# A change to a kernel

A Trainium2 kernel in raw Bass. Each change is traced through the code before it is run; then its result is given, and at the end why.

## The inputs

The reference program's inputs, by name, type and shape:

~~~text
x: float32 [12500, 256]
src: int32 [212500]
dst: int32 [212500]
edge_weight: float32 [212500]
L0_ffn_gamma: float32 [256]
L0_ffn_beta: float32 [256]
L0_ffn_Wr: float32 [256, 8]
L0_ffn_br: float32 [8]
L0_ffn_W1: float32 [8, 256, 512]
L0_ffn_b1: float32 [8, 512]
L0_ffn_W2: float32 [8, 512, 256]
L0_ffn_b2: float32 [8, 256]
~~~

## The kernel

This version passes the check below. Parts that the changes do not touch are left out, as marked.

~~~python
import numpy as np
import concourse.bass as bass
from concourse import mybir
from contextlib import ExitStack
F32 = mybir.dt.float32
F32R = mybir.dt.float32r
BF16 = mybir.dt.bfloat16
I32 = mybir.dt.int32
U32 = mybir.dt.uint32
ALU = mybir.AluOpType
ACT = mybir.ActivationFunctionType
AX = mybir.AxisListType
P = 128
N, D = 12500, 256
NEDGE = 212500
E, H = 8, 512
EPS = 1e-5
KD, KH = D // P, H // P
EROWS, ECOLS = 125, NEDGE // 125
EBLK = -(-ECOLS // P)
ELAST = ECOLS - (EBLK - 1) * P
EPARTS = ((0, 112), (112, EROWS))
EHALF = ((0, 7 * P), (7 * P, ECOLS))
HALF = 2
EARLY = 1
ROW0 = 9
PICK = 8
ROUNDS = -(-EBLK * EROWS // PICK)
G = 7
TILES = -(-N // P)
GROUPS = TILES // G
PARTS = ((0, 4), (4, G))
PAIRS = [(s, min(s + 2, G)) for s in range(0, G, 2)]
NP = len(PAIRS)
LAST = N - (TILES - 1) * P
PAIR = 2 * P
NPAIR = (2 * N - E) // PAIR + E
CAP = (TILES + 2) * P
SPARE = 2
TABLE = NPAIR + 7
SLOTS = E * CAP + SPARE * P
META = 4
ROW = D + META
OUT_ROWS = N + PAIR
SB = 4
PIECES = E * KD
ZB = 2
MB = 4
YB = 4
UN = 4
RZ = 3
TAIL = UN + NPAIR % UN
def wait_from(engine, sem, value):
    if not isinstance(value, int) or value > 0:
        engine.wait_ge(sem, value)
def used(g, q):
    return NP * g + max(q - 1, 0)
def wait_apart(engine, sem, value, apart):
    engine.wait_ge(sem, value)
    engine.sem_inc(apart, 1)
X_STEPS = 26
STATS_STEPS = 26
ROUTE_STEPS = 16
PLACE_STEPS = 10
def experts(nc, engine, tile_expert, i):
    _, numbers = nc.values_load_multi_w_load_instructions(
        tile_expert[0:1, bass.ds(UN * i, 8)], engines=(engine.engine,), min_val=0, max_val=E - 1,
        skip_runtime_bounds_check_because="the table is cut off at the last expert")
    return numbers
class Steps:
    def __init__(self, engine, sem, start):
        self.engine, self.sem, self.start, self.n = engine, sem, start, 0
# ... lines 73 to 75 left out
    def wait(self, apart=None):
# ... lines 77 to 79 left out
    def then(self, ins):
        self.did(ins)
        self.wait()
def build(nc, x, src, dst, edge_weight, gamma, beta, Wr, br, W1, b1, W2, b2, out):
    ctx = ExitStack()
    with ctx:
        def sb(name, shape, dt):
            return ctx.enter_context(nc.sbuf_tensor(name, shape, dt))
        def sem(name):
            return ctx.enter_context(nc.semaphore(name))
        slots = nc.dram_tensor("slots", [SLOTS, ROW], F32, kind="Internal").ap()
        b1_dram = nc.dram_tensor("b1_dram", [E, H], F32, kind="Internal").ap()
        w1 = sb("w1", [P, E, 2, KD, H], F32R)
        w1h, w1l = w1[:, :, 0, :, :], w1[:, :, 1, :, :]
        w2h = sb("w2h", [P, E, KH, D], F32R)
        w2l = sb("w2l", [P, E, KH, D], F32R)
# ... lines 96 to 98 left out
        before = sb("before", [P, P], BF16)
# ... lines 100 to 104 left out
        gam = sb("gam", [P, KD], F32)
        bet = sb("bet", [P, KD], F32)
        wr = sb("wr", [P, KD, E], F32)
        wrg = sb("wrg", [P, KD, E], F32)
        brb = sb("brb", [P, E], F32)
        lbias = sb("lbias", [P, E], F32)
        bet_e = sb("bet_e", [P, KD, E, E], F32)
        top = sb("top", [P, PICK], F32)
        pkey = sb("pkey", [P, PICK], F32)
        pw = sb("pw", [P, PICK], F32)
# ... lines 115 to 144 left out
        which = sb("which", [P, 2, G], F32)
# ... lines 146 to 171 left out
        b1T = sb("b1T", [P, E * KH], F32)
        def front(name, shape, dt):
            return front_ctx.enter_context(nc.sbuf_tensor(name, shape, dt))
        front_ctx = ExitStack()
        table = front("table", [P, KD, D], F32)
        b1row = front("b1row", [E, H], F32)
        XG = G * D
        arena_x = front("arena_x", [P, 3 * XG], F32)
        arena_z = front("arena_z", [P, RZ * G * ROW], F32)
        stage_more = front("stage_more", [P, H], F32)
        xg = [arena_x[:, b * XG:(b + 1) * XG].rearrange("p (s d) -> p s d", s=G) for b in range(2)]
        xn = arena_x[:, 2 * XG:3 * XG].rearrange("p (s d) -> p s d", s=G)
        stage = [arena_z[:, i * H:(i + 1) * H] for i in range(3)] + [stage_more[:, :]]
        scaled = [arena_z[:, 3 * H:4 * H], arena_x[:, 2 * XG + 4 * D:2 * XG + 4 * D + H]]
        betb = arena_z[:, 4 * H:4 * H + KD * P].rearrange("p (k m) -> p k m", k=KD)
        table_id = arena_x[:, XG:XG + KD * D].rearrange("p (k d) -> p k d", k=KD)
        newer = arena_x[:, XG + KD * D:XG + 2 * KD * D].bitcast(I32).rearrange("p (k d) -> p k d", k=KD)
# ... lines 189 to 191 left out
        ECT = EBLK * EROWS
# ... lines 193 to 218 left out
        psum = ctx.enter_context(nc.psum_tensor("psum", [P, 8, 512], F32))
        bank = [psum[:, i, :] for i in range(8)]
        s_const = sem("s_const")
        dve_passed = sem("dve_passed")
        pool_passed = sem("pool_passed")
        raw_in = [sem(f"raw_in{h}") for h in range(2)]
        small_in = sem("small_in")
# ... lines 226 to 237 left out
        hot_ready = sem("hot_ready")
        new_ready = sem("new_ready")
        table_ready = sem("table_ready")
        stage_in = [sem(f"stage_in{i}") for i in range(SB)]
        w_high = sem("w_high")
        w_product = sem("w_product")
        w_low = sem("w_low")
        w_read = sem("w_read")
        bias_added = sem("bias_added")
        bias_out = sem("bias_out")
        b1_in = sem("b1_in")
        b2_in = sem("b2_in")
        lbias_mm = sem("lbias_mm")
        lbias_ready = sem("lbias_ready")
        wrg_ready = sem("wrg_ready")
# ... lines 253 to 260 left out
        xT_mm = sem("xT_mm")
# ... lines 262 to 307 left out
        def _(sp):
# ... lines 309 to 311 left out
                sp.dma_start(gam[:, :], gamma.rearrange("(k p) -> p k", p=P)).then_inc(small_in, 16)
                sp.dma_start(bet[:, :], beta.rearrange("(k p) -> p k", p=P)).then_inc(small_in, 16)
            sp.dma_start(brb[:, :], br.rearrange("(a e) -> a e", a=1).to_broadcast([P, E])).then_inc(small_in, 16)
            sp.dma_start(b1row[:, :], b1).then_inc(small_in, 16)
            sp.wait_ge(block_turned, EBLK)
            def load_x(g, b, h, full=True):
                lo, hi = PARTS[h]
                if full or h == 0:
                    sp.dma_start(xg[b][:, lo:hi, :], x_tiled[:, bass.ds(g * G + lo, hi - lo), :]).then_inc(x_in[b][h], 16)
                else:
                    sp.dma_start(xg[b][:, lo:hi - 1, :], x_tiled[:, g * G + lo:g * G + hi - 1, :]).then_inc(x_in[b][h], 16)
                    sp.dma_start(xg[b][0:LAST, G - 1, :], x[(TILES - 1) * P:N, :]).then_inc(x_in[b][h], 16)
            def turn_over(g, b, load=True, full=True):
                for h, (lo, hi) in enumerate(PARTS):
                    sp.wait_ge(g_added, NP * g + (hi + 1) // 2)
                    sp.dma_start(out_tiled[:, bass.ds(g * G + lo, hi - lo), :], x1g[:, lo:hi, :]).then_inc(x1_out[h], 16)
                    if load:
                        load_x(g + 2, b, h, full)
            w1_pieces = W1.rearrange("(i u) (k p) h -> i u k p h", u=2, p=P)
            w2_pieces = W2.rearrange("(i u) (k p) d -> i u k p d", u=2, p=P)
            def load_w1(i, b):
                before = SB * i + b + 1 - SB
                wait_from(sp, w_read, before)
                wait_from(sp, w_product, before)
                sp.dma_start(stage[b], w1_pieces[bass.ds(i, 1), b // 2, b % 2, :, :].rearrange("a p h -> p (a h)")).then_inc(stage_in[b], 16)
            for b in range(SB):
                load_w1(0, b)
            for h in range(2):
                load_x(0, 0, h)
            with sp.Fori(1, E // 2) as i:
                for b in range(SB):
                    load_w1(i, b)
            def load_w2(i, b):
                sp.dma_start(stage[b].rearrange("p (k d) -> p k d", k=2),
                             w2_pieces[bass.ds(i, 1), b // 2, 2 * (b % 2):2 * (b % 2) + 2, :, :].rearrange("a k p d -> p (a k) d")).then_inc(stage_in[b], 16)
            for b in range(SB):
                sp.wait_ge(w_read, PIECES - SB + b + 1)
                sp.wait_ge(w_product, PIECES - SB + b + 1)
                load_w2(0, b)
            def more_w2(lo, hi):
                with sp.Fori(lo, hi) as i:
                    for b in range(SB):
                        sp.wait_ge(w_low, PIECES + SB * (i - 1) + b + 1)
                        load_w2(i, b)
            more_w2(1, HALF)
            sp.wait_ge(table_ready, 1)
            for h in range(2):
                load_x(1, 1, h)
            more_w2(HALF, E // 2)
            sp.wait_ge(bias_added, 1)
            sp.dma_start(b1_dram, b1row[:, :]).then_inc(bias_out, 16)
            for u in range(2):
                turn_over(u, u)
            sp.wait_ge(bias_out, 16)
            with nc.allow_non_contiguous_dma(reason="a column for each expert and block"):
                sp.dma_start(b1T[:, :], b1_dram.rearrange("e (k p) -> p (e k)", p=P)).then_inc(b1_in, 16)
            for g in range(2, GROUPS - 3):
                turn_over(g, g % 2)
            turn_over(GROUPS - 3, 1, full=False)
            turn_over(GROUPS - 2, 0, load=False)
            lo, hi = PARTS[1]
            sp.wait_ge(g_added, NP * GROUPS)
            sp.dma_start(out_tiled[:, (GROUPS - 1) * G:(GROUPS - 1) * G + lo, :], x1g[:, 0:lo, :]).then_inc(x1_out[0], 16)
            sp.dma_start(out_tiled[:, (GROUPS - 1) * G + lo:TILES - 1, :], x1g[:, lo:G - 1, :]).then_inc(x1_out[1], 16)
            sp.dma_start(out[(TILES - 1) * P:N, :], x1g[0:LAST, G - 1, :]).then_inc(x1_out[1], 16)
            sp.wait_ge(s_const, 4)
            sp.dma_start(out[N:OUT_ROWS, :].rearrange("(n p) d -> p n d", p=P), filler[:, :, 0:D]).then_inc(filled, 16)
            sp.dma_start(slots[E * CAP:SLOTS, :].rearrange("(n p) d -> p n d", p=P), filler[:, :, :]).then_inc(filled, 16)
            sp.wait_ge(tables_ready, 1)
# ... lines 381 to 386 left out
            sp.wait_ge(filled, 16 * (E + 2))
            for b in range(RZ):
                sp.wait_ge(sent[b], 16 * 2 * G * len(range(b, GROUPS, RZ)))
            def pair_row(i, u):
                return sp.value_load(tile_i[0:1, 1, bass.ds(UN * i + u, 1)], min_val=0, max_val=SLOTS - PAIR)
            def load_z(r, u):
                sp.dma_start(zin[u % ZB][:, :, :], slots[bass.ds(r, PAIR), :].rearrange("(p n) d -> p n d", n=2)).then_inc(z_in[u % ZB], 16)
# ... lines 394 to 411 left out
        def _(pool):
# ... lines 413 to 426 left out
                               base=0, pattern=[[1, P]], channel_multiplier=-1)
            pool.memset(ones[:, :], 1.0)
            pool.memset(table[:, :, :], 0.0)
            pool.memset(bet_e[:, :, :, :], 0.0)
            pool.iota(first_no[:, :], pattern=[[0, 1]], base=1 - ROW0 * ECOLS, channel_multiplier=1, allow_small_or_imprecise_dtypes=True)
            pool.memset(score, 0.0).then_inc(score_zeroed, 1)
            pool.memset(running[:, :, 1:G + 1], 1.0)
# ... lines 434 to 439 left out
            pool.iota(base_e[:, :], pattern=[[CAP, E]], base=0, channel_multiplier=0, allow_small_or_imprecise_dtypes=True)
            pool.iota(rowok[:, :], pattern=[[0, 1]], base=0, channel_multiplier=1, allow_small_or_imprecise_dtypes=True)
            pool.iota(tok[:, :], pattern=[[P, G]], base=0, channel_multiplier=1, allow_small_or_imprecise_dtypes=True).then_inc(s_const, 1)
            def low(ready, c, target, full, high):
                wait_apart(pool, ready, c, pool_passed)
                pool.tensor_tensor(target, full, high, ALU.subtract).then_inc(w_low, 1)
            pool.wait_ge(block_turned, EBLK)
            pool.memset(table_id[:, :, :], 0.0).then_inc(scratch_ready, 1)
            def fetch(r):
                wait_apart(pool, wanted_ready, r + 1, pool_passed)
                for j in range(PICK):
                    pool.indirect_dma_start(pw[:, j:j + 1], None, edge_weight.rearrange("(n a) -> n a", a=1),
                                            bass.IndirectOffsetOnAxis(ap=wanted[:, j:j + 1], axis=0)).then_inc(weights_in, 16)
            fetch(0)
            with pool.Fori(0, E) as e:
                for k in range(KD):
                    wait_apart(pool, w_high, 2 * e + k + 1, pool_passed)
                    low(w_product, 2 * e + k + 1, w1l[:, bass.ds(e, 1), k, :].rearrange("p a h -> p (a h)"), scaled[k],
                        w1h[:, bass.ds(e, 1), k, :].rearrange("p a h -> p (a h)").bitcast(F32))
            def low2(lo, hi):
                with pool.Fori(lo, hi) as i:
                    for b in range(SB):
                        e, k = 2 * i + b // 2, b % 2
                        low(w_high, PIECES + SB * i + b + 1, w2l[:, bass.ds(e, 1), 2 * k:2 * k + 2, :].rearrange("p a k d -> p (a k d)"), stage[b],
                            w2h[:, bass.ds(e, 1), 2 * k:2 * k + 2, :].rearrange("p a k d -> p (a k d)").bitcast(F32))
            low2(0, HALF)
            pool.wait_ge(n_max_ready, 1)
            most = pool.value_load(n_max[0:1, 0:1], min_val=0, max_val=ECT)
            with pool.If(most > PICK):
                with pool.Fori(1, ROUNDS) as r:
                    with pool.If(most > PICK * r):
                        fetch(r)
            low2(HALF, E // 2)
            def send(g, b, full=True):
                wait_apart(pool, routed, g + 1, pool_passed)
                for s in range(G):
# ... lines 476 to 509 left out
        def _(pe):
# ... lines 511 to 523 left out
            for k in range(KD):
                last = nc.tensor.matmul(bank[6][:, 0:E], betb[:, k, :], wr[:, k, :], start=(k == 0), stop=(k == KD - 1))
            last.then_inc(lbias_mm, 1)
            def bias_product(e):
                for k in range(KD):
                    n = KD * e + k
                    pe.wait_ge(stage_in[n % SB], 16 * (n // SB) + 16)
                    nc.tensor.matmul(bank[7][0:E, :], bet_e[:, k, e, :], stage[n % SB], start=(n == 0), stop=(n == PIECES - 1)).then_inc(w_read, 1)
            for e in range(EARLY):
                bias_product(e)
            pe.wait_ge(n_max_ready, 1)
            most = pe.value_load(n_max[0:1, 0:1], min_val=0, max_val=ECT)
            def picks(r, late=()):
                pe.wait_ge(diag_ready, r + 1)
                for q in range(2):
                    nc.tensor.matmul(bank[q], ones[:, :], diag_key[:, 4 * q:4 * q + 4, :].rearrange("p j n -> p (j n)"), start=True, stop=True)
                    last = nc.tensor.matmul(bank[2 + q], ones[:, :], diag_no[:, 4 * q:4 * q + 4, :].rearrange("p j n -> p (j n)"), start=True, stop=True)
                last.then_inc(rows_ready, 1)
                for j in range(PICK):
                    if j < len(late):
                        bias_product(late[j])
                    pe.wait_ge(hot_ready, PICK * r + j + 1)
                    for m in range(KD):
                        last = nc.tensor.matmul(bank[4 * (1 - j % 2) + m], hot_s[j % 2][:, m * P:(m + 1) * P],
                                                hot_d[j % 2].rearrange("p a n -> p (a n)"), start=True, stop=True)
                    last.then_inc(new_ready, 1)
            picks(0, late=range(EARLY, E))
            with pe.If(most > PICK):
                with pe.Fori(1, ROUNDS) as r:
                    with pe.If(most > PICK * r):
# ... lines 554 to 586 left out
            def group(g, b, x_side=True, z_side=True, older=True):
                if x_side:
                    turn_x(g, 0)
                    turn_x(g, 1)
                    edge_product(g, 0)
                    turn_x(g, 2)
                    turn_x(g, 3)
                if older:
                    ranks(g - 2)
                if x_side:
                    edge_product(g, 1)
                if z_side:
                    turn_z(g - 1, 0, (g - 1) % RZ)
                    turn_z(g - 1, 1, (g - 1) % RZ)
                    logits(g - 1, 0)
                for q in range(2, NP):
                    if x_side:
                        edge_product(g, q)
                    if z_side:
                        turn_z(g - 1, q, (g - 1) % RZ)
                        logits(g - 1, q - 1)
                if z_side:
                    logits(g - 1, NP - 1)
# ... lines 610 to 614 left out
            ranks(GROUPS - 1)
            pe.wait_ge(routed, GROUPS)
            nc.tensor.matmul(bank[6][:, 0:E], onesb[:, :], earlier[:, :, G], start=True, stop=True).then_inc(count_mm, 1)
            pe.wait_ge(tables_ready, 1)
            pe.wait_ge(w_low, 2 * PIECES)
            def turn_pair(i, u):
                j, b = UN * i + u, u % 2
                pe.wait_ge(z_in[u % ZB], 16 * (UN // ZB) * i + 16 * (u // ZB) + 16)
# ... lines 623 to 673 left out
        def _(dve):
# ... lines 675 to 678 left out
                def half(a):
                    return a[0:EROWS, left:right]
# ... lines 681 to 685 left out
                t.then(v.tensor_tensor(half(src_i), half(src_i), half(place_raw), ALU.bitwise_or))
                v.scalar_tensor_tensor(out=half(key_raw), in0=half(junk), scalar=float(D), in1=half(key_raw), op0=ALU.is_lt, op1=ALU.mult).then_inc(keys_ready, 1)
            dve.wait_ge(s_const, 4)
            dve.wait_ge(small_in, 80)
            for k in range(KD):
                v.tensor_scalar(wrg[:, k, :], wr[:, k, :], gam[:, k:k + 1], None, ALU.mult)
                v.tensor_copy(bet_e[:, k, :, :].rearrange("p a b -> p (a b)")[:, 0:E * E:E + 1], bet[:, k:k + 1].to_broadcast([P, E]))
                last = v.tensor_scalar(betb[:, k, :], ones[:, :], bet[:, k:k + 1], None, ALU.mult)
            last.then_inc(wrg_ready, 1)
            dve.wait_ge(block_out, 4)
# ... lines 696 to 815 left out
                        pick_round(r, edge_before + per_round * r)
            v.memset(gap[:, :], 0.0).then_inc(table_ready, 1)
            v.tensor_tensor(lbias[:, :], bank[6][:, 0:E], brb[:, :], ALU.add).then_inc(lbias_ready, 1)
            dve.wait_ge(w_read, PIECES)
            v.tensor_tensor(b1row[:, :], bank[7][0:E, :], b1row[:, :], ALU.add).then_inc(bias_added, 1)
            def route(g, b, full=True):
                t = Steps(dve, route_step, ROUTE_STEPS * g)
                dve.wait_ge(logits_ready, NP * g + NP)
                t.did(v.tensor_tensor(lg[:, :, :], bank[6][:, 0:G * E].rearrange("p (s e) -> p s e", s=G), over_tiles(lbias[:, :]), ALU.add))
                yield
                for k, l in ((0, lg), (1, lg2)):
                    t.wait()
                    t.did(v.tensor_reduce(best[:, k, :], l[:, :, :], AX.X, ALU.max))
                    yield
                    t.wait()
                    t.did(v.tensor_tensor(tmp8[:, :, :], l[:, :, :], over_experts(best[:, k, :]), ALU.is_equal))
                    yield
                    t.wait()
                    t.did(v.tensor_tensor(tmp8[:, :, :], tmp8[:, :, :], over_tiles(first_e[:, :]), ALU.mult))
                    yield
                    t.wait()
                    t.did(v.tensor_reduce(which[:, k, :], tmp8[:, :, :], AX.X, ALU.max))
                    yield
                    t.wait()
                    t.did(v.tensor_tensor(oh[:, k, :, :], over_tiles(first_e[:, :]), over_experts(which[:, k, :]), ALU.is_equal))
                    yield
                    if k == 0:
                        t.wait()
                        t.did(v.scalar_tensor_tensor(out=lg2[:, :, :], in0=oh[:, 0, :, :], scalar=-3.0e38, in1=lg[:, :, :], op0=ALU.mult, op1=ALU.add))
                        yield
                v.tensor_tensor(gap[:, :], best[:, 1, :], best[:, 0, :], ALU.subtract).then_inc(gap_ready, 1)
                t.wait()
                by_tile = chosen[:, :, 1:G + 1].rearrange("p e s -> p s e")
                t.did(v.tensor_tensor(by_tile, oh[:, 0, :, :], oh[:, 1, :, :], ALU.add))
                if not full:
                    t.did(v.tensor_scalar(rowok[:, :], rowok[:, :], float(LAST), None, ALU.is_lt))
                    t.wait()
                    t.did(v.tensor_scalar(chosen[:, :, G], chosen[:, :, G], rowok[:, :], None, ALU.mult))
                yield
                t.wait(apart=dve_passed)
                v.tensor_tensor_scan(out=earlier[:, :, :].rearrange("p e s -> p (e s)"), data0=running[:, :, :].rearrange("p e s -> p (e s)"),
                                     data1=chosen[:, :, :].rearrange("p e s -> p (e s)"), initial=0.0, op0=ALU.mult, op1=ALU.add).then_inc(chosen_ready, 1)
                yield
                t.did(v.tensor_copy(zg[b][:, :, D], tok[:, :]))
                t.did(v.tensor_scalar(zg[b][:, :, D + 1], which[:, 0, :], -1.0, float(E), ALU.mult, ALU.add))
                t.wait()
                t.did(v.tensor_scalar(tok[:, :], tok[:, :], float(G * P), None, ALU.add))
                assert t.n == ROUTE_STEPS or not full, t.n
                yield
            def place(g, b):
                t = Steps(dve, place_step, PLACE_STEPS * g)
                dve.wait_ge(rank_ready, g + 1)
                t.did(v.tensor_tensor(rank[:, :, :], bank[7][:, 0:G * E].rearrange("p (e s) -> p s e", e=E), over_tiles(base_e[:, :]), ALU.add))
                t.did(v.tensor_copy(chosen[:, :, 0], earlier[:, :, G]))
                dve.wait_ge(egap_ready, g + 1)
                t.did(v.tensor_scalar(esum[:, :], egap[:, :], 1.0, None, ALU.add))
                yield
                t.wait()
                t.did(v.reciprocal(wtop[:, :], esum[:, :]))
                t.did(v.tensor_tensor(tmp8b[:, :, :], oh[:, 0, :, :], rank[:, :, :], ALU.mult))
                yield
                t.wait()
                t.did(v.tensor_copy(zg[b][:, :, D + 2], wtop[:, :]))
                t.did(v.tensor_tensor(wsec[:, :], egap[:, :], wtop[:, :], ALU.mult))
                with nc.allow_low_precision(reason="summed in float32, whole numbers below 2^24"):
                    t.did(v.tensor_reduce(pos[b][:, 0, :], tmp8b[:, :, :], AX.X, ALU.add))
                yield
                t.wait()
                t.did(v.tensor_tensor(zg[b][:, :, D + 3], wsec[:, :], wtop[:, :], ALU.subtract))
                t.did(v.tensor_tensor(tmp8b[:, :, :], oh[:, 1, :, :], rank[:, :, :], ALU.mult))
                yield
                t.wait()
                with nc.allow_low_precision(reason="summed in float32, whole numbers below 2^24"):
                    v.tensor_reduce(pos[b][:, 1, :], tmp8b[:, :, :], AX.X, ALU.add).then_inc(routed, 1)
                assert t.n == PLACE_STEPS, t.n
            def group(g, b, first=False, last=False, loads=1):
                t = Steps(dve, stats_step, STATS_STEPS * g)
                scales = iter(()) if last else x_scales(g + 1, 1 - b, loads)
                router = iter(()) if first else route(g - 1, (g - 1) % RZ)
                places = iter(()) if g < 2 else place(g - 2, (g - 2) % RZ)
                def fill(steps):
                    next(steps, None)
                if not first:
                    for _ in range(4):
                        fill(scales)
                for _ in places:
                    fill(scales)
                def add(q):
                    lo, hi = PAIRS[q]
                    if not first:
                        for h, part in enumerate(PARTS):
                            if lo == part[0]:
                                dve.wait_ge(x1_out[h], 16 * g)
                        dve.wait_ge(z_ready, G * (g - 1) + hi)
                    dve.wait_ge(g_ready, NP * g + q + 1)
                    v.tensor_tensor(x1g[:, lo:hi, :], bank[2 + q % 2][:, 0:(hi - lo) * D].rearrange("p (s d) -> p s d", d=D),
                                    xg[b][:, lo:hi, :], ALU.add).then_inc(g_added, 1)
                def stats(q):
                    dve.wait_ge(g_added, NP * g + q + 1)
                    for s in range(*PAIRS[q]):
                        t.did(v.bn_stats(bn6[:, 0, s, :], x1g[:, s, :]))
                        for _ in range(6 if q < 2 else 2):
                            fill(scales)
                add(0)
                add(1)
                for q in range(2, NP):
                    stats(q - 2)
                    add(q)
                for q in range(NP - 2, NP):
                    stats(q)
                fill(scales)
                t.wait(apart=dve_passed)
                for s in range(G):
                    t.did(v.bn_aggr(mv[:, 0, s, :], bn6[:, 0, s, :]))
                fill(scales)
                fill(router)
                t.wait()
                t.did(v.tensor_scalar(var_u[:, 0, :], mv[:, 0, :, 1], 1.0 + EPS, EPS * EPS, ALU.mult, ALU.add))
                fill(scales)
                fill(router)
                for _ in rsqrt(t, 0):
                    fill(scales)
                    fill(router)
                t.wait()
                shifts(0, z_scale_ready)
                for _ in scales:
                    pass
                for _ in router:
                    pass
                assert t.n == STATS_STEPS, t.n
            group(0, 0, first=True)
            group(1, 1)
            for g in range(2, GROUPS - 2):
                group(g, g % 2)
            group(GROUPS - 2, 0, loads=2)
            group(GROUPS - 1, 1, last=True)
            for _ in place(GROUPS - 2, (GROUPS - 2) % RZ):
                pass
            for _ in route(GROUPS - 1, (GROUPS - 1) % RZ, full=False):
                pass
            for _ in place(GROUPS - 1, (GROUPS - 1) % RZ):
                pass
# ... lines 958 to 997 left out
            def w_stage(i, u, e):
                j, b = UN * i + u, u % 2
                wait_from(dve, h_mm, 2 * (j - 1))
                v.tensor_copy(w1s[b][:, :, :, :].rearrange("p w k h -> p (w k h)"), w1[:, bass.ds(e, 1), :, :, :].rearrange("p a w k h -> p (a w k h)")).then_inc(w_staged, 1)
# ... lines 1002 to 1021 left out
                    h_low(i, u + 1, 1)
                y_rows(i, u)
                y_bias(i, u, es[u])
            dve.wait_ge(tables_ready, 1)
            es = experts(nc, dve, tile_i[:, 0, :], 0)
            w_stage(0, 0, es[0])
            w_stage(0, 1, es[1])
# ... lines 1029 to 1045 left out
        def _(act):
            def copy(out_, in_):
                return nc.scalar.activation(out_, in_, ACT.Copy)
# ... lines 1049 to 1059 left out
                if q == 3:
                    ins = copy(tv[0:ELAST, EBLK - 1, :], bv[0:ELAST, full, 0:EROWS])
                ins.then_inc(block_out, 1)
            act.wait_ge(small_in, 80)
            def high1(i, b):
                e, k = 2 * i + b // 2, b % 2
                act.wait_ge(stage_in[b], 16 * i + 16)
                nc.scalar.activation(w1h[:, bass.ds(e, 1), k, :].rearrange("p a h -> p (a h)"), stage[b], ACT.Copy,
                                     scale=gam[:, k:k + 1]).then_inc(w_high, 1)
                wait_from(act, w_low, SB * i + b - 1)
                nc.scalar.activation(scaled[k], stage[b], ACT.Copy, scale=gam[:, k:k + 1]).then_inc(w_product, 1)
            for b in range(SB):
                high1(0, b)
            with act.Fori(1, E // 2) as i:
                for b in range(SB):
                    high1(i, b)
            def high2(lo, hi):
                with act.Fori(lo, hi) as i:
                    for b in range(SB):
                        e, k = 2 * i + b // 2, b % 2
                        act.wait_ge(stage_in[b], 16 * i + 16 * (PIECES // SB) + 16)
                        copy(w2h[:, bass.ds(e, 1), 2 * k:2 * k + 2, :].rearrange("p a k d -> p (a k d)"), stage[b]).then_inc(w_high, 1)
            high2(0, HALF)
            def x_norm(g, s, b):
                wait_from(act, xT_mm, NP * (g - 1) + s // 2 + 1)
                nc.scalar.activation(xn[:, s, :], xg[b][:, s, :], ACT.Identity, scale=rs[:, 1, s:s + 1],
# ... lines 1086 to 1095 left out
            def z_copy(g, q):
                act.wait_ge(zT_mm, NP * g + q + 1)
                wait_from(act, logits_ready, used(g, q))
                copy(zT[q % 2][:, 0:width(q)], bank[4 + q % 2][:, 0:width(q)]).then_inc(zT_ready, 1)
            def exp_gap(g):
                act.wait_ge(gap_ready, g + 1)
                nc.scalar.activation(egap[:, :], gap[:, :], ACT.Exp).then_inc(egap_ready, 1)
            def group(g, b, x_side=True, z_side=True, older=True):
                if x_side:
                    act.wait_ge(x_scale_ready, g + 1)
                    for s in range(3):
                        x_norm(g, s, b)
                    x_copy(g, 0)
                    x_norm(g, 3, b)
                    x_norm(g, 4, b)
                    x_copy(g, 1)
                    x_norm(g, 5, b)
                    x_norm(g, 6, b)
                    x_copy(g, 2)
                if older:
                    exp_gap(g - 2)
                if z_side:
                    act.wait_ge(z_scale_ready, g)
                    wait_from(act, sent[(g - 1) % RZ], 16 * 2 * G * ((g - 1) // RZ))
                    for s in range(4):
                        z_norm(g - 1, s, (g - 1) % RZ)
                    z_copy(g - 1, 0)
                if x_side:
                    x_copy(g, 3)
                if z_side:
                    z_norm(g - 1, 4, (g - 1) % RZ)
                    z_norm(g - 1, 5, (g - 1) % RZ)
                    z_copy(g - 1, 1)
                    z_norm(g - 1, 6, (g - 1) % RZ)
                    z_copy(g - 1, 2)
                    z_copy(g - 1, 3)
            act.wait_ge(table_ready, 1)
            act.wait_ge(w_low, PIECES)
            group(0, 0, z_side=False, older=False)
            high2(HALF, E // 2)
            act.wait_ge(w_low, 2 * PIECES)
            group(1, 1, older=False)
            for g in range(2, GROUPS):
                group(g, g % 2)
            group(GROUPS, 0, x_side=False)
            exp_gap(GROUPS - 1)
            nc.scalar.activation(first_gelu[:, :], ident[:, 0:1], ACT.Gelu)
            def x_high(i, u):
                j, b = UN * i + u, u % 2
                act.wait_ge(zx_mm, j + 1)
                wait_from(act, h_mm, 2 * (j - 1))
                copy(xh[b][:, :], bank[b]).then_inc(xh_ready, 1)
# ... lines 1148 to 1178 left out
                if left > 1:
                    hidden(i, u + 1, es[u + 1])
            act.wait_ge(tables_ready, 1)
            act.wait_ge(b1_in, 16)
            es = experts(nc, act, tile_i[:, 0, :], 0)
            x_high(0, 0)
            x_high(0, 1)
# ... lines 1186 to 1196 left out
_INS = ['x', 'src', 'dst', 'edge_weight', 'L0_ffn_gamma', 'L0_ffn_beta', 'L0_ffn_Wr', 'L0_ffn_br', 'L0_ffn_W1', 'L0_ffn_b1',
        'L0_ffn_W2', 'L0_ffn_b2']
def kernel(**inputs):
# ... lines 1200 to 1203 left out
    for name in _INS:
        a = np.ascontiguousarray(inputs[name])
        arrays[f"in_{name}_dram"] = a
        args.append(nc.dram_tensor(f"in_{name}_dram", a.shape, mybir.dt.from_np(a.dtype), kind="ExternalInput").ap())
    args.append(nc.dram_tensor("out_0_dram", (OUT_ROWS, D), F32, kind="ExternalOutput").ap())
# ... lines 1209 to 1212 left out
~~~

## The check

Each version is built for the chip and then run in the instruction-level simulator with its race detector on. The run must end, and the outputs must be finite and agree with the reference within bounds. A version can fail by a data race, a semaphore race, a deadlock, NaN or inf, wrong values, a read of memory that it has not written, or a refusal by the build. The simulator fills memory that was never written with NaN and refuses most reads of bytes that still belong to an earlier tile.

## Change 1, to the kernel above

~~~diff
--- before.py
+++ after.py
@@ -21,8 +21,6 @@
 ELAST = ECOLS - (EBLK - 1) * P
 EPARTS = ((0, 112), (112, EROWS))
 EHALF = ((0, 7 * P), (7 * P, ECOLS))
-HALF = 2
-EARLY = 1
 ROW0 = 9
 PICK = 8
 ROUNDS = -(-EBLK * EROWS // PICK)
@@ -42,8 +40,13 @@
 META = 4
 ROW = D + META
 OUT_ROWS = N + PAIR
-SB = 4
 PIECES = E * KD
+WHOLE = 2 * PIECES
+BESIDE = 12
+FIRST_BESIDE = 2
+WBUFS = 5
+MIDDLE = PIECES + WBUFS
+WBUF = [n % 2 if n < BESIDE else (n - BESIDE) % WBUFS for n in range(WHOLE)]
 ZB = 2
 MB = 4
 YB = 4
@@ -55,6 +58,10 @@
         engine.wait_ge(sem, value)
 def used(g, q):
     return NP * g + max(q - 1, 0)
+def turn_of(n):
+    return sum(WBUF[m] == WBUF[n] for m in range(n))
+def last_user(n):
+    return max((m for m in range(n) if WBUF[m] == WBUF[n]), default=-1)
 def wait_apart(engine, sem, value, apart):
     engine.wait_ge(sem, value)
     engine.sem_inc(apart, 1)
@@ -88,7 +95,6 @@
         def sem(name):
             return ctx.enter_context(nc.semaphore(name))
         slots = nc.dram_tensor("slots", [SLOTS, ROW], F32, kind="Internal").ap()
-        b1_dram = nc.dram_tensor("b1_dram", [E, H], F32, kind="Internal").ap()
         w1 = sb("w1", [P, E, 2, KD, H], F32R)
         w1h, w1l = w1[:, :, 0, :, :], w1[:, :, 1, :, :]
         w2h = sb("w2h", [P, E, KH, D], F32R)
@@ -108,7 +114,7 @@
         wrg = sb("wrg", [P, KD, E], F32)
         brb = sb("brb", [P, E], F32)
         lbias = sb("lbias", [P, E], F32)
-        bet_e = sb("bet_e", [P, KD, E, E], F32)
+        b1raw = sb("b1raw", [P, E * KH], F32)
         top = sb("top", [P, PICK], F32)
         pkey = sb("pkey", [P, PICK], F32)
         pw = sb("pw", [P, PICK], F32)
@@ -174,15 +180,14 @@
             return front_ctx.enter_context(nc.sbuf_tensor(name, shape, dt))
         front_ctx = ExitStack()
         table = front("table", [P, KD, D], F32)
-        b1row = front("b1row", [E, H], F32)
+        wst_new = front("wst_new", [P, 2 * H], F32)
         XG = G * D
         arena_x = front("arena_x", [P, 3 * XG], F32)
         arena_z = front("arena_z", [P, RZ * G * ROW], F32)
         stage_more = front("stage_more", [P, H], F32)
         xg = [arena_x[:, b * XG:(b + 1) * XG].rearrange("p (s d) -> p s d", s=G) for b in range(2)]
         xn = arena_x[:, 2 * XG:3 * XG].rearrange("p (s d) -> p s d", s=G)
-        stage = [arena_z[:, i * H:(i + 1) * H] for i in range(3)] + [stage_more[:, :]]
-        scaled = [arena_z[:, 3 * H:4 * H], arena_x[:, 2 * XG + 4 * D:2 * XG + 4 * D + H]]
+        wst = [wst_new[:, i * H:(i + 1) * H] for i in range(2)] + [arena_x[:, 2 * XG + i * H:2 * XG + (i + 1) * H] for i in range(WBUFS - 2)]
         betb = arena_z[:, 4 * H:4 * H + KD * P].rearrange("p (k m) -> p k m", k=KD)
         table_id = arena_x[:, XG:XG + KD * D].rearrange("p (k d) -> p k d", k=KD)
         newer = arena_x[:, XG + KD * D:XG + 2 * KD * D].bitcast(I32).rearrange("p (k d) -> p k d", k=KD)
@@ -238,14 +243,12 @@
         hot_ready = sem("hot_ready")
         new_ready = sem("new_ready")
         table_ready = sem("table_ready")
-        stage_in = [sem(f"stage_in{i}") for i in range(SB)]
+        stage_in = [sem(f"stage_in{i}") for i in range(WBUFS)]
         w_high = sem("w_high")
-        w_product = sem("w_product")
         w_low = sem("w_low")
         w_read = sem("w_read")
-        bias_added = sem("bias_added")
-        bias_out = sem("bias_out")
         b1_in = sem("b1_in")
+        bias_ready = sem("bias_ready")
         b2_in = sem("b2_in")
         lbias_mm = sem("lbias_mm")
         lbias_ready = sem("lbias_ready")
@@ -312,7 +315,6 @@
                 sp.dma_start(gam[:, :], gamma.rearrange("(k p) -> p k", p=P)).then_inc(small_in, 16)
                 sp.dma_start(bet[:, :], beta.rearrange("(k p) -> p k", p=P)).then_inc(small_in, 16)
             sp.dma_start(brb[:, :], br.rearrange("(a e) -> a e", a=1).to_broadcast([P, E])).then_inc(small_in, 16)
-            sp.dma_start(b1row[:, :], b1).then_inc(small_in, 16)
             sp.wait_ge(block_turned, EBLK)
             def load_x(g, b, h, full=True):
                 lo, hi = PARTS[h]
@@ -329,51 +331,45 @@
                         load_x(g + 2, b, h, full)
             w1_pieces = W1.rearrange("(i u) (k p) h -> i u k p h", u=2, p=P)
             w2_pieces = W2.rearrange("(i u) (k p) d -> i u k p d", u=2, p=P)
-            def load_w1(i, b):
-                before = SB * i + b + 1 - SB
-                wait_from(sp, w_read, before)
-                wait_from(sp, w_product, before)
-                sp.dma_start(stage[b], w1_pieces[bass.ds(i, 1), b // 2, b % 2, :, :].rearrange("a p h -> p (a h)")).then_inc(stage_in[b], 16)
-            for b in range(SB):
-                load_w1(0, b)
+            def load_w(n):
+                m = last_user(n)
+                if m >= 0:
+                    sp.wait_ge(w_low, m + 1)
+                    if m >= PIECES:
+                        sp.wait_ge(w_read, m - PIECES + 1)
+                i, u, k = (n % PIECES) // 4, (n // 2) % 2, n % 2
+                if n < PIECES:
+                    sp.dma_start(wst[WBUF[n]].rearrange("p (k d) -> p k d", k=2),
+                                 w2_pieces[i:i + 1, u, 2 * k:2 * k + 2, :, :].rearrange("a k p d -> p (a k) d")).then_inc(stage_in[WBUF[n]], 16)
+                else:
+                    sp.dma_start(wst[WBUF[n]], w1_pieces[i:i + 1, u, k, :, :].rearrange("a p h -> p (a h)")).then_inc(stage_in[WBUF[n]], 16)
             for h in range(2):
                 load_x(0, 0, h)
-            with sp.Fori(1, E // 2) as i:
-                for b in range(SB):
-                    load_w1(i, b)
-            def load_w2(i, b):
-                sp.dma_start(stage[b].rearrange("p (k d) -> p k d", k=2),
-                             w2_pieces[bass.ds(i, 1), b // 2, 2 * (b % 2):2 * (b % 2) + 2, :, :].rearrange("a k p d -> p (a k) d")).then_inc(stage_in[b], 16)
-            for b in range(SB):
-                sp.wait_ge(w_read, PIECES - SB + b + 1)
-                sp.wait_ge(w_product, PIECES - SB + b + 1)
-                load_w2(0, b)
-            def more_w2(lo, hi):
-                with sp.Fori(lo, hi) as i:
-                    for b in range(SB):
-                        sp.wait_ge(w_low, PIECES + SB * (i - 1) + b + 1)
-                        load_w2(i, b)
-            more_w2(1, HALF)
             sp.wait_ge(table_ready, 1)
             for h in range(2):
                 load_x(1, 1, h)
-            more_w2(HALF, E // 2)
-            sp.wait_ge(bias_added, 1)
-            sp.dma_start(b1_dram, b1row[:, :]).then_inc(bias_out, 16)
             for u in range(2):
                 turn_over(u, u)
-            sp.wait_ge(bias_out, 16)
             with nc.allow_non_contiguous_dma(reason="a column for each expert and block"):
-                sp.dma_start(b1T[:, :], b1_dram.rearrange("e (k p) -> p (e k)", p=P)).then_inc(b1_in, 16)
+                sp.dma_start(b1raw[:, :], b1.rearrange("e (k p) -> p (e k)", p=P)).then_inc(b1_in, 16)
+            for n in range(2):
+                load_w(n)
             for g in range(2, GROUPS - 3):
                 turn_over(g, g % 2)
+                load_w(g)
             turn_over(GROUPS - 3, 1, full=False)
+            load_w(GROUPS - 3)
             turn_over(GROUPS - 2, 0, load=False)
+            sp.wait_ge(xT_mm, NP * GROUPS)
+            for n in range(BESIDE, BESIDE + WBUFS):
+                load_w(n)
             lo, hi = PARTS[1]
             sp.wait_ge(g_added, NP * GROUPS)
             sp.dma_start(out_tiled[:, (GROUPS - 1) * G:(GROUPS - 1) * G + lo, :], x1g[:, 0:lo, :]).then_inc(x1_out[0], 16)
             sp.dma_start(out_tiled[:, (GROUPS - 1) * G + lo:TILES - 1, :], x1g[:, lo:G - 1, :]).then_inc(x1_out[1], 16)
             sp.dma_start(out[(TILES - 1) * P:N, :], x1g[0:LAST, G - 1, :]).then_inc(x1_out[1], 16)
+            for n in range(BESIDE + WBUFS, WHOLE):
+                load_w(n)
             sp.wait_ge(s_const, 4)
             sp.dma_start(out[N:OUT_ROWS, :].rearrange("(n p) d -> p n d", p=P), filler[:, :, 0:D]).then_inc(filled, 16)
             sp.dma_start(slots[E * CAP:SLOTS, :].rearrange("(n p) d -> p n d", p=P), filler[:, :, :]).then_inc(filled, 16)
@@ -427,7 +423,6 @@
                                base=0, pattern=[[1, P]], channel_multiplier=-1)
             pool.memset(ones[:, :], 1.0)
             pool.memset(table[:, :, :], 0.0)
-            pool.memset(bet_e[:, :, :, :], 0.0)
             pool.iota(first_no[:, :], pattern=[[0, 1]], base=1 - ROW0 * ECOLS, channel_multiplier=1, allow_small_or_imprecise_dtypes=True)
             pool.memset(score, 0.0).then_inc(score_zeroed, 1)
             pool.memset(running[:, :, 1:G + 1], 1.0)
@@ -440,9 +435,6 @@
             pool.iota(base_e[:, :], pattern=[[CAP, E]], base=0, channel_multiplier=0, allow_small_or_imprecise_dtypes=True)
             pool.iota(rowok[:, :], pattern=[[0, 1]], base=0, channel_multiplier=1, allow_small_or_imprecise_dtypes=True)
             pool.iota(tok[:, :], pattern=[[P, G]], base=0, channel_multiplier=1, allow_small_or_imprecise_dtypes=True).then_inc(s_const, 1)
-            def low(ready, c, target, full, high):
-                wait_apart(pool, ready, c, pool_passed)
-                pool.tensor_tensor(target, full, high, ALU.subtract).then_inc(w_low, 1)
             pool.wait_ge(block_turned, EBLK)
             pool.memset(table_id[:, :, :], 0.0).then_inc(scratch_ready, 1)
             def fetch(r):
@@ -451,25 +443,12 @@
                     pool.indirect_dma_start(pw[:, j:j + 1], None, edge_weight.rearrange("(n a) -> n a", a=1),
                                             bass.IndirectOffsetOnAxis(ap=wanted[:, j:j + 1], axis=0)).then_inc(weights_in, 16)
             fetch(0)
-            with pool.Fori(0, E) as e:
-                for k in range(KD):
-                    wait_apart(pool, w_high, 2 * e + k + 1, pool_passed)
-                    low(w_product, 2 * e + k + 1, w1l[:, bass.ds(e, 1), k, :].rearrange("p a h -> p (a h)"), scaled[k],
-                        w1h[:, bass.ds(e, 1), k, :].rearrange("p a h -> p (a h)").bitcast(F32))
-            def low2(lo, hi):
-                with pool.Fori(lo, hi) as i:
-                    for b in range(SB):
-                        e, k = 2 * i + b // 2, b % 2
-                        low(w_high, PIECES + SB * i + b + 1, w2l[:, bass.ds(e, 1), 2 * k:2 * k + 2, :].rearrange("p a k d -> p (a k d)"), stage[b],
-                            w2h[:, bass.ds(e, 1), 2 * k:2 * k + 2, :].rearrange("p a k d -> p (a k d)").bitcast(F32))
-            low2(0, HALF)
             pool.wait_ge(n_max_ready, 1)
             most = pool.value_load(n_max[0:1, 0:1], min_val=0, max_val=ECT)
             with pool.If(most > PICK):
                 with pool.Fori(1, ROUNDS) as r:
                     with pool.If(most > PICK * r):
                         fetch(r)
-            low2(HALF, E // 2)
             def send(g, b, full=True):
                 wait_apart(pool, routed, g + 1, pool_passed)
                 for s in range(G):
@@ -524,30 +503,21 @@
             for k in range(KD):
                 last = nc.tensor.matmul(bank[6][:, 0:E], betb[:, k, :], wr[:, k, :], start=(k == 0), stop=(k == KD - 1))
             last.then_inc(lbias_mm, 1)
-            def bias_product(e):
-                for k in range(KD):
-                    n = KD * e + k
-                    pe.wait_ge(stage_in[n % SB], 16 * (n // SB) + 16)
-                    nc.tensor.matmul(bank[7][0:E, :], bet_e[:, k, e, :], stage[n % SB], start=(n == 0), stop=(n == PIECES - 1)).then_inc(w_read, 1)
-            for e in range(EARLY):
-                bias_product(e)
             pe.wait_ge(n_max_ready, 1)
             most = pe.value_load(n_max[0:1, 0:1], min_val=0, max_val=ECT)
-            def picks(r, late=()):
+            def picks(r):
                 pe.wait_ge(diag_ready, r + 1)
                 for q in range(2):
                     nc.tensor.matmul(bank[q], ones[:, :], diag_key[:, 4 * q:4 * q + 4, :].rearrange("p j n -> p (j n)"), start=True, stop=True)
                     last = nc.tensor.matmul(bank[2 + q], ones[:, :], diag_no[:, 4 * q:4 * q + 4, :].rearrange("p j n -> p (j n)"), start=True, stop=True)
                 last.then_inc(rows_ready, 1)
                 for j in range(PICK):
-                    if j < len(late):
-                        bias_product(late[j])
                     pe.wait_ge(hot_ready, PICK * r + j + 1)
                     for m in range(KD):
                         last = nc.tensor.matmul(bank[4 * (1 - j % 2) + m], hot_s[j % 2][:, m * P:(m + 1) * P],
                                                 hot_d[j % 2].rearrange("p a n -> p (a n)"), start=True, stop=True)
                     last.then_inc(new_ready, 1)
-            picks(0, late=range(EARLY, E))
+            picks(0)
             with pe.If(most > PICK):
                 with pe.Fori(1, ROUNDS) as r:
                     with pe.If(most > PICK * r):
@@ -615,8 +585,15 @@
             ranks(GROUPS - 1)
             pe.wait_ge(routed, GROUPS)
             nc.tensor.matmul(bank[6][:, 0:E], onesb[:, :], earlier[:, :, G], start=True, stop=True).then_inc(count_mm, 1)
+            for n in range(PIECES):
+                e, k = n // KD, n % KD
+                pe.wait_ge(stage_in[WBUF[PIECES + n]], 16 * turn_of(PIECES + n) + 16)
+                for hb in range(KH):
+                    last = nc.tensor.matmul(bank[7][:, KH * e + hb:KH * e + hb + 1], wst[WBUF[PIECES + n]][:, hb * P:(hb + 1) * P], bet[:, k:k + 1],
+                                            start=(n == 0 and hb == 0), stop=(n == PIECES - 1 and hb == KH - 1))
+                last.then_inc(w_read, 1)
             pe.wait_ge(tables_ready, 1)
-            pe.wait_ge(w_low, 2 * PIECES)
+            pe.wait_ge(w_low, WHOLE)
             def turn_pair(i, u):
                 j, b = UN * i + u, u % 2
                 pe.wait_ge(z_in[u % ZB], 16 * (UN // ZB) * i + 16 * (u // ZB) + 16)
@@ -686,10 +663,9 @@
                 t.then(v.tensor_tensor(half(src_i), half(src_i), half(place_raw), ALU.bitwise_or))
                 v.scalar_tensor_tensor(out=half(key_raw), in0=half(junk), scalar=float(D), in1=half(key_raw), op0=ALU.is_lt, op1=ALU.mult).then_inc(keys_ready, 1)
             dve.wait_ge(s_const, 4)
-            dve.wait_ge(small_in, 80)
+            dve.wait_ge(small_in, 64)
             for k in range(KD):
                 v.tensor_scalar(wrg[:, k, :], wr[:, k, :], gam[:, k:k + 1], None, ALU.mult)
-                v.tensor_copy(bet_e[:, k, :, :].rearrange("p a b -> p (a b)")[:, 0:E * E:E + 1], bet[:, k:k + 1].to_broadcast([P, E]))
                 last = v.tensor_scalar(betb[:, k, :], ones[:, :], bet[:, k:k + 1], None, ALU.mult)
             last.then_inc(wrg_ready, 1)
             dve.wait_ge(block_out, 4)
@@ -816,8 +792,15 @@
                         pick_round(r, edge_before + per_round * r)
             v.memset(gap[:, :], 0.0).then_inc(table_ready, 1)
             v.tensor_tensor(lbias[:, :], bank[6][:, 0:E], brb[:, :], ALU.add).then_inc(lbias_ready, 1)
-            dve.wait_ge(w_read, PIECES)
-            v.tensor_tensor(b1row[:, :], bank[7][0:E, :], b1row[:, :], ALU.add).then_inc(bias_added, 1)
+            def low(n):
+                e, k = (n % PIECES) // KD, n % KD
+                dve.wait_ge(w_high, n + 1)
+                if n < PIECES:
+                    v.tensor_tensor(w2l[:, e, 2 * k:2 * k + 2, :].rearrange("p k d -> p (k d)"), wst[WBUF[n]],
+                                    w2h[:, e, 2 * k:2 * k + 2, :].rearrange("p k d -> p (k d)").bitcast(F32), ALU.subtract).then_inc(w_low, 1)
+                else:
+                    v.scalar_tensor_tensor(out=w1l[:, e, k, :], in0=wst[WBUF[n]], scalar=gam[:, k:k + 1], in1=w1h[:, e, k, :].bitcast(F32),
+                                           op0=ALU.mult, op1=ALU.subtract).then_inc(w_low, 1)
             def route(g, b, full=True):
                 t = Steps(dve, route_step, ROUTE_STEPS * g)
                 dve.wait_ge(logits_ready, NP * g + NP)
@@ -943,6 +926,8 @@
                 for _ in router:
                     pass
                 assert t.n == STATS_STEPS, t.n
+                if g > FIRST_BESIDE:
+                    low(g - FIRST_BESIDE - 1)
             group(0, 0, first=True)
             group(1, 1)
             for g in range(2, GROUPS - 2):
@@ -951,6 +936,8 @@
             group(GROUPS - 1, 1, last=True)
             for _ in place(GROUPS - 2, (GROUPS - 2) % RZ):
                 pass
+            for n in range(BESIDE - 1, MIDDLE):
+                low(n)
             for _ in route(GROUPS - 1, (GROUPS - 1) % RZ, full=False):
                 pass
             for _ in place(GROUPS - 1, (GROUPS - 1) % RZ):
@@ -1022,6 +1009,12 @@
                     h_low(i, u + 1, 1)
                 y_rows(i, u)
                 y_bias(i, u, es[u])
+            for n in range(MIDDLE, WHOLE):
+                low(n)
+            dve.wait_ge(w_read, PIECES)
+            dve.wait_ge(b1_in, 16)
+            v.tensor_tensor(b1T[:, :], bank[7][:, 0:E * KH], b1raw[:, :], ALU.add).then_inc(bias_ready, 1)
+            dve.wait_ge(w_low, WHOLE)
             dve.wait_ge(tables_ready, 1)
             es = experts(nc, dve, tile_i[:, 0, :], 0)
             w_stage(0, 0, es[0])
@@ -1060,26 +1053,14 @@
                 if q == 3:
                     ins = copy(tv[0:ELAST, EBLK - 1, :], bv[0:ELAST, full, 0:EROWS])
                 ins.then_inc(block_out, 1)
-            act.wait_ge(small_in, 80)
-            def high1(i, b):
-                e, k = 2 * i + b // 2, b % 2
-                act.wait_ge(stage_in[b], 16 * i + 16)
-                nc.scalar.activation(w1h[:, bass.ds(e, 1), k, :].rearrange("p a h -> p (a h)"), stage[b], ACT.Copy,
-                                     scale=gam[:, k:k + 1]).then_inc(w_high, 1)
-                wait_from(act, w_low, SB * i + b - 1)
-                nc.scalar.activation(scaled[k], stage[b], ACT.Copy, scale=gam[:, k:k + 1]).then_inc(w_product, 1)
-            for b in range(SB):
-                high1(0, b)
-            with act.Fori(1, E // 2) as i:
-                for b in range(SB):
-                    high1(i, b)
-            def high2(lo, hi):
-                with act.Fori(lo, hi) as i:
-                    for b in range(SB):
-                        e, k = 2 * i + b // 2, b % 2
-                        act.wait_ge(stage_in[b], 16 * i + 16 * (PIECES // SB) + 16)
-                        copy(w2h[:, bass.ds(e, 1), 2 * k:2 * k + 2, :].rearrange("p a k d -> p (a k d)"), stage[b]).then_inc(w_high, 1)
-            high2(0, HALF)
+            act.wait_ge(small_in, 64)
+            def high(n):
+                e, k = (n % PIECES) // KD, n % KD
+                act.wait_ge(stage_in[WBUF[n]], 16 * turn_of(n) + 16)
+                if n < PIECES:
+                    copy(w2h[:, e, 2 * k:2 * k + 2, :].rearrange("p k d -> p (k d)"), wst[WBUF[n]]).then_inc(w_high, 1)
+                else:
+                    nc.scalar.activation(w1h[:, e, k, :], wst[WBUF[n]], ACT.Copy, scale=gam[:, k:k + 1]).then_inc(w_high, 1)
             def x_norm(g, s, b):
                 wait_from(act, xT_mm, NP * (g - 1) + s // 2 + 1)
                 nc.scalar.activation(xn[:, s, :], xg[b][:, s, :], ACT.Identity, scale=rs[:, 1, s:s + 1],
@@ -1130,15 +1111,17 @@
                     z_copy(g - 1, 2)
                     z_copy(g - 1, 3)
             act.wait_ge(table_ready, 1)
-            act.wait_ge(w_low, PIECES)
             group(0, 0, z_side=False, older=False)
-            high2(HALF, E // 2)
-            act.wait_ge(w_low, 2 * PIECES)
             group(1, 1, older=False)
             for g in range(2, GROUPS):
                 group(g, g % 2)
+                high(g - FIRST_BESIDE)
             group(GROUPS, 0, x_side=False)
+            for n in range(BESIDE, MIDDLE):
+                high(n)
             exp_gap(GROUPS - 1)
+            for n in range(MIDDLE, WHOLE):
+                high(n)
             nc.scalar.activation(first_gelu[:, :], ident[:, 0:1], ACT.Gelu)
             def x_high(i, u):
                 j, b = UN * i + u, u % 2
@@ -1179,7 +1162,7 @@
                 if left > 1:
                     hidden(i, u + 1, es[u + 1])
             act.wait_ge(tables_ready, 1)
-            act.wait_ge(b1_in, 16)
+            act.wait_ge(bias_ready, 1)
             es = experts(nc, act, tile_i[:, 0, :], 0)
             x_high(0, 0)
             x_high(0, 1)
~~~

### Trace

1. Hunks in order.
- Constants: `HALF`, `EARLY`, `SB` go. `WHOLE`=32, `BESIDE`=12, `WBUFS`=5, `MIDDLE`=21 and `WBUF` come, with helpers `turn_of` and `last_user`.
- Memory: `b1_dram`, `bet_e`, `b1row`, `stage`, `scaled` go. `b1raw`, `wst_new` and `wst` (two buffers in `wst_new`, three in the `xn` third of `arena_x`) come.
- Semaphores: five `stage_in`; `w_product`, `bias_added`, `bias_out` go; `bias_ready` comes.
- SP: the `b1row` load goes, weight loads are spread over the groups, W2 first, and `b1raw` is loaded straight from `b1`.
- Pool: the `bet_e` memset and all `low` work go.
- PE: `bias_product` goes; 64 one-column matmuls into bank 7 come after `count_mm`.
- DVE: `small_in` 64, `low(n)`, and the `b1T` sum.
- ACT: `small_in` 64, `high(n)`, and a wait on `bias_ready`.

2. Counts. GROUPS=14, NP=4, PIECES=16. SP issues `load_w` 0,1, then 2..10 in the loop, 11, 12..16, 17..31. ACT runs 0..11 through `high(g - FIRST_BESIDE)`, g=2..13, then 12..20 and 21..31. DVE runs 0..10 through `low(g - FIRST_BESIDE - 1)`, g=3..13, then `range(BESIDE - 1, MIDDLE)` = 11..20, then 21..31. Each piece occurs once on each engine, in order, so `w_high` n+1 and `w_low` m+1 mean what they say.

3. `small_in`: five DMAs made 80, and dropping `b1row` makes 64. Both printed waits changed. PE reads `bet` without its own wait, but first passes `routed`, which comes from DVE after its `small_in` wait. That closes the operand.

4. Buffer turns. Pieces 0,2,..,10 use buffer 0, so `turn_of(12)`=6 and the wait is 112, the seventh load. Piece 14 is the first in buffer 2, wait 16. Piece 17 is buffer 0's eighth, wait 128. `load_w(17)` waits `w_low` 13; `load_w(21)` waits `w_low` 17 and `w_read` 1; `load_w(31)` waits `w_low` 27 and `w_read` 11. Since `low(m)` waits `w_high` m+1, reuse is ordered after ACT, DVE and PE readers alike. Two loads of one buffer are never in flight on one semaphore, which the Trainium skill's DMA page warns about.

5. The `xn` part: offsets 0, 512, 1024 of 1792 floats, ending at 1536, inside `xn`. Do transposes still read it? `sp.wait_ge(xT_mm, NP * GROUPS)` is 56, the last transpose of group 13, and no `x_norm` follows. Closed.

6. Does the SP queue block itself? At g=2, `load_w(2)` waits `w_low` 1, from `low(0)` at the end of DVE group 3. Group 3 needs `x1_out` at 48 and the x of group 4, both issued by `turn_over(2)` beforehand. In the middle, `load_w(7)` waits `low(5)` at the end of DVE group 8, and `turn_over(7)` precedes it. `high(5)` follows ACT group 7, which needs DVE group 6 for its scales. At the end, `load_w(11)` waits `low(9)` in DVE group 12, served by `turn_over(11)`. `load_w(13)` waits `low(11)`, which needs `high(11)` after ACT group 13; neither needs a later SP line. No cycle.

7. The tail. DVE `place(12)` needs `exp_gap(12)`, inside ACT `group(GROUPS, ...)` and before `high(12)`. DVE then does 11..20 while ACT does 12..20; loads 17..20 need only `low(12)`..`low(15)`. ACT `exp_gap(13)` waits on `route(13)`, after `low(20)`. PE's products wait `routed` 14, from `place(13)`, after `exp_gap(13)`. Load 21 then needs `w_read` 1, and ACT is already free for `high(21)`. On the printed lines this runs through; DVE's table lines between are left out.

8. Bank 7. The last rank read, in `place(13)`, precedes `routed` 14, which PE awaits. Only the first matmul has `start`. It writes 128 partitions, so by the Trainium skill's PSUM page the whole bank's bits clear in all four quadrants. Columns 1..31 then overwrite at k=0 and add at k=1. Column KH*e+hb receives the sum of W1[e, k·128+q, hb·128+p]·beta, matching `b1.rearrange("e (k p) -> p (e k)")`. Raw W1 with `bet` is what the removed product used. Operands are both F32, [128,128] and [128,1].

9. Does PE overwrite bank 7 before `b1T` is formed? DVE waits `w_read` 16 and `b1_in` 16. PE may start `turn_pair` on `w_low` 32, but `x_high` reads `bank[b]`, and ACT reaches `x_high` only after `bias_ready`. Hidden products wait on `xh`. `turn_pair`'s body is partly left out; what is printed puts its result in banks 0 and 1.

10. Arithmetic and legality. `low` for W1 is wst·gam − w1h, the former `scaled` minus high. W2 is wst − w2h. All DVE inputs there are SBUF from partition 0, so the quadrant hang does not arise. `b1T` has one PSUM input, which VectorE may read. W2 pieces have [128, 2, 256] on both sides; e=2i+u matches n//2.

11. Read-after-write on weights. DVE waits `w_low` 32 before `w_stage`; PE waits the same before pairs. W1 high halves are covered, since each `low` awaited `w_high`. `b1raw` is read after `b1_in`.

12. Lifetimes past the front phase. `front_ctx` is a separate stack, so later tensors could reuse its bytes; those lines are left out. `w_stage` follows `w_low` 32 and `w_read` 16. ACT's `x_high` follows `bias_ready`. SP's `load_z` is looser: printed waits give `w_low` 27, `w_read` 11, `filled` and `sent`, so pieces 27..31 may still be in use. If `zin` lay over `wst`, that would race. The address of `zin` is not printed, so this stays open and cannot decide the case.

13. Space: `wst_new` adds 2048 bytes over `b1row`; `bet_e` to `b1raw` returns 384. The total cannot be formed.

14. Forecast. No printed line gives a cycle, a missed count, or an unordered reuse. The riskiest new accesses are the refills of `wst`, closed by `sp.wait_ge(w_low, m + 1)` with `sp.wait_ge(w_read, m - PIECES + 1)`. The remaining doubt is a data race of `load_z` with the last pieces, should their bytes be shared. A pass is the likelier outcome.

Verdict before the run: it passes the check (chance of passing: 60 in 100).

### Result

The version failed with a data race.

~~~text
RaceCondition: Single-core race (core 0)
WRITE(zin0) without proper synchronization with prior op READ(arena_x) which is PE instruction #911, but this WRITE is only synchronized with PE instructions through #894. The current op is SDMA packets on HWDGE queue of SP (qSPDynamicHW) engines 0,1,2,3,4,5,6,7,8,9,10,11,12,13,14,15 (#109 on engine 0).
Prior Instruction I-2998 :  PE Matmult wait:S[stage_in4]>=64 out=[dt.float32@psum_set+3612:[[4096, 128], [1, 1]]] in=[dt.float32@bet_set+1:[[2, 128], [1, 1]], dt.float32@arena_x_set+4608:[[5376, 128], [1, 128]]] start_tensor_calc=False stop_tensor_calc=False tile_size=(128, 128) tile_position=(0, 0) 
Current Instruction I-358 :  SP DMACopy out=[dt.float32@zin0_set:[[520, 128], [1, 520]], R64[SP_bcreg0_lo:SP_bcreg0_hi]] in=[dt.float32@slots_set:R[SP_tmp_356][[520, 128], [1, 520]], R64[SP_bcreg0_lo:SP_bcreg0_hi]] queue=qSPDynamicHW mode=Copy oob_is_err=True cce_op=AluOpType.bypass single_packet=False ant_dge_precooked=True  update:S[z_in0]+=16
~~~

## Trying a fix

Step 12 found it: `load_z` writes `zin0` over `arena_x`. PE #911 at +4608 is piece 31's first product, in `wst[4]` with `stage_in4` at 64; SP knows PE only through #894, which is `w_read` 11. `load_z` must wait for all readers.

~~~diff
--- before.py
+++ after.py
@@ -381,4 +381,6 @@
                 for h in range(2):
                     sp.wait_ge(x_in[b][h], 16 * GROUPS // 2 + 16 * (b + h == 2))
+            sp.wait_ge(w_low, WHOLE)
+            sp.wait_ge(w_read, PIECES)
             sp.wait_ge(filled, 16 * (E + 2))
             for b in range(RZ):
~~~

`w_read` 16 covers every PE product and `w_low` 32 covers DVE and, through `w_high`, ACT, so each reader of `wst` precedes `load_z`. SP has issued all 32 loads by then, and DVE reaches `low(31)` before its `tables_ready` wait, so no cycle is seen. No space is added. A second fault in unprinted tail lines, hidden by the first, remains the main risk. Chance of passing: 82 in 100.

The patched version passed the check.

The run confirms that the two waits, taken together, close the race and that no second fault shows in the simulator; the patched version was not run on a chip. That the waits make no cycle rested in part on left-out lines, among them those that raise `tables_ready`; the run bears it out. Neither wait was tested alone: the message names only the PE read, so the run does not show that `w_low` was needed. The patch cures the fault and gives up the overlap of the first `load_z` with the last weight pieces. No line of the change is given up.

## Why change 1 failed

The deciding rule, that reused bytes need an ordered last reader, comes from the message. Before the change, ACT waited `w_low` 2·PIECES before group 1, and PE's bias products came before the groups, so `routed` and `sent` covered the staging reads.

The Trainium skill's architecture page says that the engines run in parallel and synchronize only through semaphores, so on a chip `load_z` could overwrite piece 31 before PE reads it and spoil the bias (not run).

The trace in hindsight. Step 12 found the hazard, and its counts are right. It then left the point open because "The address of `zin` is not printed", and step 14 treated that as leaning to a pass. Its words "cannot decide the case" are false: this point decided it. Step 14's "No printed line gives ... an unordered reuse" also passes over the reuse that step 12 had left without an order.

The address is indeed not printed, but the printed lines hint at the purpose of the stack: `arena_x` is entered through `front_ctx = ExitStack()`, apart from `ctx`, which is of use mainly if it is closed early and its bytes are reused. The change also moved staging reads to the end of the front phase. With no printed SP wait on the last five pieces, a race was likelier than a pass. Step 14's riskiest access should have been `load_z`, not the refills, which steps 4 and 5 close. The patched version passed with those refills unchanged.

To carry over. When a change moves the last use of buffers in a separately scoped arena to a later point, check that each write of the next phase to those bytes, by a DMA or by an engine, is ordered after the last accesses to them, directly or through other waits. An order after the reader that freed the last refill is not enough.
